# A change to a kernel

A Trainium2 kernel in Tile. Each change is traced through the code before it is run; then its result is given, and at the end why.

## The inputs

The reference program's inputs, by name, type and shape:

~~~text
L0_attn_x: float32 [16, 256, 128]
L0_attn_W_in: float32 [128, 256]
L0_attn_conv_x_w: float32 [4, 1, 128]
L0_attn_conv_x_b: float32 [128]
L0_attn_conv_z_w: float32 [4, 1, 128]
L0_attn_conv_z_b: float32 [128]
L0_attn_W_xdbl: float32 [128, 96]
L0_attn_W_dt: float32 [64, 128]
L0_attn_inv_dt: float32 [128]
L0_attn_D: float32 [128]
L0_attn_W_out: float32 [256, 128]
L0_attn_b_out: float32 [128]
L0_ffn_Wqkv: float32 [6, 128, 3072]
L0_ffn_q_scale: float32 [6, 64]
L0_ffn_k_scale: float32 [6, 64]
L0_ffn_Wo: float32 [6, 1024, 128]
L0_ffn_ln_g: float32 [6, 128]
L0_ffn_ln_b: float32 [6, 128]
L0_ffn_W1: float32 [6, 128, 682]
L0_ffn_b1: float32 [6, 682]
L0_ffn_W2: float32 [6, 341, 128]
L0_ffn_b2: float32 [6, 128]
~~~

## The kernel

This version passes the check below.

~~~python
from contextlib import ExitStack
import concourse.bass as bass
import concourse.tile as tile
from concourse import mybir
from concourse._compat import with_exitstack
from concourse.masks import make_identity
FP = mybir.dt.float32
BF = mybir.dt.bfloat16
AF = mybir.ActivationFunctionType
ALU = mybir.AluOpType
AX = mybir.AxisListType
B, L, DM = 16, 256, 128
NT = B * L
DEPTH = 6
H, DH, W = 16, 64, 32
NP = H // 2
DI = 341
CH = [(0, 128), (128, 128), (256, DI - 256)]
NS, DTR = 16, 64
G = 512
NG = NT // G
NB = L // 128
VW = DH + 1
@with_exitstack
def tile_kernel(ctx: ExitStack, tc: tile.TileContext, a, out):
    nc = tc.nc
    PSUM = bass.MemoryType.PSUM
    const = ctx.enter_context(tc.tile_pool(name="const", bufs=1))
    wts = ctx.enter_context(tc.tile_pool(name="wts", bufs=1))
    p = ctx.enter_context(tc.tile_pool(name="at", bufs=1))
    ff = ctx.enter_context(tc.tile_pool(name="ff", bufs=1))
    mb = ctx.enter_context(tc.tile_pool(name="mb", bufs=1))
    ps = ctx.enter_context(tc.tile_pool(name="ps", bufs=3, space=PSUM))
    ps1 = ctx.enter_context(tc.tile_pool(name="ps1", bufs=2, space=PSUM))
    def psum(name):
        return ps.tile([128, 1024], FP, name=name, tag="ps")
    def bank(name):
        return ps1.tile([128, G], FP, name=name, tag="ps1")
    xT = const.tile([128, B, L + 1], FP, name="xT")
    nc.gpsimd.memset(xT[64:128, :, 0:1], 0.0)
    halves = ((slice(0, 64), 0), (slice(64, 128), 1))
    sT = const.tile([128, NT], FP, name="sT")
    x_rows = a["x"].rearrange("(n p) d -> p n d", p=128)
    out_rows = out.rearrange("(n p) d -> p n d", p=128)
    ident = const.tile([128, 128], FP, name="ident")
    make_identity(nc, ident)
    mhalf = const.tile([128, 2 * H], FP, name="mhalf")
    nc.gpsimd.memset(mhalf, -0.5)
    mask_f = p.tile([128, 2, 64], FP, name="mask_f")
    nc.gpsimd.dma_start(out=mask_f, in_=a["mask"])
    mask = const.tile([128, 2, 64], BF, name="mask")
    nc.vector.tensor_copy(mask, mask_f)
    ident_h = const.tile([128, 128], BF, name="ident_h")
    nc.vector.tensor_copy(ident_h, ident)
    rot = const.tile([128, NB, 4, DH], FP, name="rot")
    nc.gpsimd.dma_start(out=rot, in_=a["rot"])
    lnp = const.tile([128, 2, DEPTH], FP, name="lnp")
    nc.gpsimd.dma_start(out=lnp, in_=a["ln"])
    b1 = const.tile([128, DEPTH, 6], FP, name="b1")
    nc.gpsimd.dma_start(out=b1, in_=a["b1"])
    b2 = const.tile([128, DEPTH], FP, name="b2")
    nc.gpsimd.dma_start(out=b2, in_=a["b2"])
    w_in = const.tile([128, 2 * DM], FP, name="w_in")
    nc.gpsimd.dma_start(out=w_in, in_=a["W_in"])
    w_xd = const.tile([128, DTR + 2 * NS], FP, name="w_xd")
    nc.gpsimd.dma_start(out=w_xd, in_=a["W_xdbl"])
    w_dt = const.tile([DTR, DM], FP, name="w_dt")
    nc.gpsimd.dma_start(out=w_dt, in_=a["W_dt"])
    w_out = const.tile([128, 2, DM], FP, name="w_out")
    nc.gpsimd.dma_start(out=w_out, in_=a["W_out"].rearrange("(c p) m -> p c m", p=128))
    mp = const.tile([128, 13], FP, name="mp")
    nc.gpsimd.dma_start(out=mp, in_=a["mp"])
    wqkv_of, wo_of, ffw_of, tab_of = {}, {}, {}, {}
    def load_wqkv(layer, i):
        w = wts.tile([128, H * DH], FP, name=f"wqkv{i}")
        nc.sync.dma_start(out=w, in_=a["Wqkv"][layer, :, i * 1024 : (i + 1) * 1024])
        wqkv_of[layer, i] = w
    def load_wo(layer):
        wo = wts.tile([128, NP, DM], FP, name="wo")
        nc.sync.dma_start(out=wo, in_=a["Wo"][layer].rearrange("(c p) m -> p c m", p=128))
        wo_of[layer] = wo
    def load_ffn_weights(layer):
        w1 = wts.tile([128, 2 * DI], FP, name="w1")
        nc.sync.dma_start(out=w1, in_=a["W1"][layer])
        w2 = wts.tile([128, 3, DM], FP, name="w2")
        for c, (c0, n) in enumerate(CH):
            nc.sync.dma_start(out=w2[0:n, c, :], in_=a["W2"][layer, c0 : c0 + n, :])
        ffw_of[layer] = w1, w2
    def load_tab(layer):
        qks = wts.tile([128, 4 * DH], FP, name="qks", bufs=2)
        nc.gpsimd.dma_start(out=qks, in_=a["qks"][layer].partition_broadcast(128))
        tab = wts.tile([128, NB, 4 * DH], FP, name="tab", bufs=2)
        nc.vector.tensor_tensor(
            tab,
            rot.rearrange("p n f d -> p n (f d)"),
            qks.unsqueeze(1).to_broadcast([128, NB, 4 * DH]),
            ALU.mult,
        )
        tab_of[layer] = tab
    def row_stats(pool, xt):
        mv = pool.tile([128, 4, 2], FP, name="mv", bufs=2)
        for i in range(4):
            st = pool.tile([128, 6], FP, name="st", bufs=2)
            nc.vector.bn_stats(st, xt[:, i, :])
            nc.vector.bn_aggr(mv[:, i, :], st)
        rstd = pool.tile([128, 4], FP, name="rstd", bufs=2)
        nc.vector.tensor_scalar_add(rstd, mv[:, :, 1], 1e-5)
        nc.gpsimd.tensor_tensor(rstd, rstd, mhalf[:, 0:4], ALU.pow)
        return mv, rstd
    def row_norm(xt, mv, rstd, name):
        pt = bank(name)
        for i in range(4):
            nc.vector.tensor_scalar(
                xt[:, i, :], xt[:, i, :], mv[:, i, 0:1], rstd[:, i : i + 1],
                ALU.subtract, ALU.mult,
            )
            nc.tensor.transpose(pt[:, i * 128 : (i + 1) * 128], xt[:, i, :], ident)
        return pt
    def load_rows(pool, g, name):
        xt = pool.tile([128, 4, DM], FP, name=name)
        nc.sync.dma_start(out=xt, in_=x_rows[:, 4 * g : 4 * g + 4, :])
        return xt
    def first_norm(g):
        xt = load_rows(ff, g, "xt")
        pt = row_norm(xt, *row_stats(ff, xt), "pt1")
        for hh, o in halves:
            nc.scalar.copy(
                xT[hh, 2 * g : 2 * g + 2, o : o + L], pt[hh].rearrange("p (s t) -> p s t", s=2)
            )
    def scan_branch():
        for g in range(NG):
            xt = load_rows(mb, g, "xt_")
            yield
            stats = row_stats(mb, xt)
            yield
            pt = row_norm(xt, *stats, "pt1")
            xg = mb.tile([128, G], FP, name="xg")
            nc.scalar.copy(xg, pt)
            yield
            cvs = []
            for half in range(2):
                pz = bank("pz")
                nc.tensor.matmul(
                    pz, w_in[:, half * 128 : (half + 1) * 128], xg, start=True, stop=True
                )
                pad = mb.tile([128, 2, L + 3], FP, name="pad")
                nc.gpsimd.memset(pad[:, :, 0:1], 0.0)
                nc.gpsimd.memset(pad[:, :, L + 1 : L + 3], 0.0)
                nc.scalar.copy(pad[:, :, 1 : L + 1], pz.rearrange("p (s t) -> p s t", s=2))
                cv = mb.tile([128, 2, L], FP, name=f"cv{half}")
                k0 = 5 * half
                nc.vector.tensor_scalar(
                    cv, pad[:, :, 0:L], mp[:, k0 : k0 + 1], mp[:, k0 + 4 : k0 + 5],
                    ALU.mult, ALU.add,
                )
                for k in range(1, 4):
                    nc.vector.scalar_tensor_tensor(
                        cv, pad[:, :, k : k + L], mp[:, k0 + k : k0 + k + 1], cv,
                        ALU.mult, ALU.add,
                    )
                cvs.append(cv.rearrange("p s t -> p (s t)"))
                yield
            for cv in cvs:
                nc.scalar.activation(cv, cv, AF.Silu)
            u, z = cvs
            yield
            pl = bank("pl")
            nc.tensor.matmul(pl[0:DTR], w_xd[:, 0:DTR], u, start=True, stop=True)
            low = mb.tile([DTR, G], FP, name="w")
            nc.scalar.copy(low, pl[0:DTR])
            yield
            pd = bank("pd")
            nc.tensor.matmul(pd, w_dt, low, start=True, stop=True)
            delta = v = mb.tile([128, G], FP, name="v")
            nc.vector.tensor_scalar(v, pd, mp[:, 10:11], mp[:, 10:11], ALU.add, ALU.add)
            e = mb.tile([128, G], FP, name="e")
            nc.scalar.activation(e, v, AF.Abs)
            nc.scalar.activation(e, e, AF.Exp, scale=-1.0)
            yield
            w = mb.tile([128, G], FP, name="w")
            nc.vector.tensor_scalar_add(w, e, 2.0)
            nc.vector.reciprocal(w, w)
            yield
            nc.gpsimd.tensor_tensor(w, w, e, ALU.mult)
            w2_ = e
            nc.gpsimd.tensor_tensor(w2_, w, w, ALU.mult)
            yield
            q = mb.tile([128, G], FP, name="q")
            nc.vector.tensor_scalar_mul(q, w2_, 1.0 / 17.0)
            for k in range(7, 0, -1):
                nc.vector.scalar_tensor_tensor(
                    q, q, 1.0 / (2 * k + 1), w2_, ALU.add, ALU.mult
                )
                if k == 4:
                    yield
            yield
            nc.vector.scalar_tensor_tensor(q, q, 1.0, w, ALU.add, ALU.mult)
            nc.vector.tensor_scalar_max(v, v, 0.0)
            nc.vector.scalar_tensor_tensor(delta, q, 2.0, v, ALU.mult, ALU.add)
            du = mb.tile([128, G], FP, name="du")
            nc.vector.tensor_tensor(du, delta, u, ALU.mult)
            nc.gpsimd.memset(delta[:, L : L + 1], 1e30)
            y = mb.tile([128, G], FP, name="xg")
            nc.vector.tensor_scalar_mul(y, u, mp[:, 11:12])
            yield
            for n in range(NS):
                pb, pc = bank("pb"), bank("pc")
                for to, col in ((pb, DTR + n), (pc, DTR + NS + n)):
                    nc.tensor.matmul(
                        to, w_xd[:, col : col + 1].to_broadcast([128, 128]), u,
                        start=True, stop=True,
                    )
                dA = mb.tile([128, G], FP, name="dA", bufs=2)
                nc.scalar.activation(dA, delta, AF.Exp, scale=-float(n + 1))
                dBu = mb.tile([128, G], FP, name="dBu")
                nc.vector.tensor_tensor(dBu, pb, du, ALU.mult)
                hs = mb.tile([128, G], FP, name="hs", bufs=2)
                nc.vector.tensor_tensor_scan(hs, dA, dBu, 0.0, ALU.mult, ALU.add)
                nc.vector.tensor_tensor(hs, pc, hs, ALU.mult)
                nc.gpsimd.tensor_tensor(y, y, hs, ALU.add)
                yield
            po = bank("po")
            nc.tensor.matmul(po, w_out[:, 0, :], y, start=True, stop=False)
            nc.tensor.matmul(po, w_out[:, 1, :], z, start=False, stop=True)
            nc.scalar.activation(
                sT[:, g * G : (g + 1) * G], po, AF.Identity, bias=mp[:, 12:13]
            )
            yield
    def feed_forward(layer, g):
        if g == 0:
            load_ffn_weights(layer)
        w1, w2 = ffw_of[layer]
        pt = bank("pt1")
        for i in range(4):
            c0 = (i % NB) * 128
            nc.tensor.transpose(
                pt[:, i * 128 : (i + 1) * 128], xT[:, 2 * g + i // NB, c0 : c0 + 128], ident
            )
        xt = ff.tile([128, 4, DM], FP, name="xt")
        nc.scalar.copy(xt, pt.rearrange("p (n d) -> p n d", n=4))
        stats = row_stats(ff, xt)
        yield
        pt = row_norm(xt, *stats, "pt1")
        xn = ff.tile([128, G], FP, name="xn")
        nc.scalar.activation(
            xn, pt, AF.Identity,
            bias=lnp[:, 1, layer : layer + 1], scale=lnp[:, 0, layer : layer + 1],
        )
        yield
        u = ff.tile([128, 3, G], FP, name="u")
        for c, (c0, n) in enumerate(CH):
            ph = psum("ph")
            for i in range(2):
                nc.tensor.matmul(
                    ph[0:n, i * G : (i + 1) * G],
                    w1[:, i * DI + c0 : i * DI + c0 + n],
                    xn,
                    start=True,
                    stop=True,
                )
            gl = ff.tile([128, G], FP, name="gl", bufs=2)
            nc.scalar.activation(
                gl[0:n], ph[0:n, G : 2 * G], AF.Gelu, bias=b1[0:n, layer, 3 + c : 4 + c]
            )
            nc.vector.scalar_tensor_tensor(
                u[0:n, c, :],
                ph[0:n, 0:G],
                b1[0:n, layer, c : c + 1],
                gl[0:n],
                ALU.add,
                ALU.mult,
            )
        yield
        po = bank("po")
        for c, (c0, n) in enumerate(CH):
            nc.tensor.matmul(po, w2[0:n, c, :], u[0:n, c, :], start=(c == 0), stop=(c == 2))
        for hh, o in halves:
            res = xT[hh, 2 * g : 2 * g + 2, o : o + L]
            nc.vector.scalar_tensor_tensor(
                res,
                po[hh].rearrange("p (s t) -> p s t", s=2),
                b2[hh, layer : layer + 1],
                res,
                ALU.add,
                ALU.add,
            )
        if layer == DEPTH - 1:
            ending.append(g)
    def end(g):
        xr = load_rows(ff, g, "xr")
        sg = ff.tile([128, 2, L], FP, name="xn")
        for hh, o in halves:
            nc.scalar.activation(sg[hh], xT[hh, 2 * g : 2 * g + 2, o : o + L], AF.Silu)
        sg = sg.rearrange("p s t -> p (s t)")
        nc.vector.tensor_tensor(sg, sg, sT[:, g * G : (g + 1) * G], ALU.mult)
        pt = bank("pt1")
        for i in range(4):
            cc = slice(i * 128, (i + 1) * 128)
            nc.tensor.transpose(pt[:, cc], sg[:, cc], ident)
        nc.vector.tensor_tensor(xr, pt.rearrange("p (n d) -> p n d", n=4), xr, ALU.add)
        nc.sync.dma_start(out=out_rows[:, 4 * g : 4 * g + 4, :], in_=xr)
    BL = B * NB
    blocks = [dict(layer=n // BL, s=n % BL // NB, blk=n % NB) for n in range(DEPTH * BL)]
    kT_of = {}
    def project(n, i):
        b = blocks[n]
        layer, s, blk = b["layer"], b["s"], b["blk"]
        if n % BL == 0:
            load_wqkv(layer, i)
            if i == 0:
                load_tab(layer)
        wq = wqkv_of[layer, i]
        xb = xT[:, s, blk * 128 : (blk + 1) * 128]
        pq = psum("pq")
        for c in range(2):
            cc = slice(c * 512, (c + 1) * 512)
            nc.tensor.matmul(pq[:, cc], xb, wq[:, cc], start=True, stop=True)
        if i == 2:
            return values(n, pq)
        sq = p.tile([128, 1024], FP, name="sq", bufs=2)
        nc.scalar.activation(sq, pq, AF.Square)
        tab = tab_of[layer]
        cos = tab[:, blk, 2 * i * DH : (2 * i + 1) * DH]
        sin = tab[:, blk, (2 * i + 1) * DH : (2 * i + 2) * DH]
        t1 = p.tile([128, 1024], FP, name="t1", bufs=5)
        nc.vector.tensor_tensor(
            t1.rearrange("p (h d) -> p h d", h=H),
            pq.rearrange("p (h d) -> p h d", h=H),
            cos.unsqueeze(1).to_broadcast([128, H, DH]),
            ALU.mult,
        )
        t2 = p.tile([128, 1024], FP, name="t2")
        nc.vector.tensor_tensor(
            t2.rearrange("p (h f d) -> p h f d", h=H, f=2),
            pq.rearrange("p (h f d) -> p h f d", h=H, f=2)[:, :, ::-1, :],
            sin.rearrange("p (f d) -> p f d", f=2)
            .unsqueeze(1)
            .to_broadcast([128, H, 2, DH // 2]),
            ALU.mult,
        )
        nc.gpsimd.tensor_tensor(t1, t1, t2, ALU.add)
        b.setdefault("sq", []).append(sq)
        b.setdefault("qk", []).append(t1)
    def values(n, pq):
        b = blocks[n]
        blk = b["blk"]
        vt = b["vt"] = p.tile([128, 2, NP * VW], FP, name="vt", bufs=2)
        v4 = vt.rearrange("p r (c d) -> p r c d", c=NP)
        nc.gpsimd.memset(v4[:, :, :, DH : DH + 1], 1.0)
        nc.scalar.copy(
            v4[:, :, :, 0:DH].rearrange("p r c d -> p c r d"),
            pq.rearrange("p (c r d) -> p c r d", c=NP, r=2),
        )
        v2 = b["v2"] = p.tile([128, 4, NP * VW], FP, name="v2", bufs=2)
        for r in range(2):
            o = r * 64
            if blk == 0:
                nc.gpsimd.memset(v2[o : o + W, 0, :], 0.0)
            else:
                before = blocks[n - 1]["vt"]
                nc.sync.dma_start(out=v2[o : o + W, 0, :], in_=before[96:128, r, :])
            nc.sync.dma_start(out=v2[o + W : o + 64, 0, :], in_=vt[0:W, r, :])
            for j in range(1, 4):
                nc.sync.dma_start(
                    out=v2[o : o + 64, j, :], in_=vt[W * (j - 1) : W * (j + 1), r, :]
                )
    def scale(n):
        b = blocks[n]
        ss = p.tile([128, 2 * H], FP, name="ss", bufs=2)
        for i in range(2):
            nc.vector.tensor_reduce(
                ss[:, i * H : (i + 1) * H],
                b["sq"][i].rearrange("p (h d) -> p h d", h=H),
                AX.X,
                ALU.add,
            )
        rn = p.tile([128, 2 * H], FP, name="rn", bufs=2)
        nc.vector.tensor_scalar_max(ss, ss, 1e-24)
        nc.gpsimd.tensor_tensor(rn, ss, mhalf, ALU.pow)
        for i in range(2):
            t3 = b["qk"][i].rearrange("p (h d) -> p h d", h=H)
            nc.gpsimd.tensor_tensor(
                t3,
                t3,
                rn[:, i * H : (i + 1) * H].unsqueeze(2).to_broadcast([128, H, DH]),
                ALU.mult,
            )
    def transposed(to, of):
        pt = psum("pt")
        for c in range(NP):
            cc = slice(c * 128, (c + 1) * 128)
            nc.tensor.transpose(pt[:, cc], of[:, cc], ident)
        nc.scalar.copy(to, pt.rearrange("p (c t) -> p c t", c=NP))
    def turn(n):
        b = blocks[n]
        s, blk = (b["layer"], b["s"]), b["blk"]
        if blk == 0:
            kT_of[s] = p.tile([128, NP, W + L], FP, name="kT", bufs=2)
            nc.gpsimd.memset(kT_of[s][:, :, 0:W], 0.0)
        b["kT"] = kT_of[s]
        b["qT"] = p.tile([128, NP, 128], FP, name="qT")
        for i in range(2):
            to = b["qT"] if i == 0 else b["kT"][:, :, W + blk * 128 : W + (blk + 1) * 128]
            transposed(to, b["qk"][i])
    def score(n):
        b = blocks[n]
        blk, qT, kT = b["blk"], b["qT"], b["kT"]
        pscore = psum("pscore")
        sc4 = pscore.rearrange("p (r c k) -> p r c k", r=2, c=NP)
        m = mask[:, 0 if blk == 0 else 1, :]
        for r in range(2):
            nc.tensor.matmul(
                sc4[:, r],
                ident_h,
                m.unsqueeze(1).to_broadcast([128, NP, 64]),
                start=True,
                stop=False,
                skip_group_check=True,
            )
        for c in range(NP):
            for j in range(4):
                jj = slice(j * W, (j + 1) * W)
                k0 = blk * 128 + j * W
                for r in range(2):
                    rr = slice(r * 64, (r + 1) * 64)
                    nc.tensor.matmul(
                        sc4[jj, r, c, :],
                        qT[rr, c, jj],
                        kT[rr, c, k0 : k0 + 64],
                        start=False,
                        stop=True,
                        skip_group_check=True,
                    )
        top = p.tile([128, H], FP, name="top", bufs=2)
        nc.vector.tensor_reduce(top, pscore.rearrange("p (h k) -> p h k", h=H), AX.X, ALU.max)
        at = b["at"] = p.tile([128, 1024], FP, name="at")
        nc.vector.tensor_tensor(
            at.rearrange("p (c r k) -> p r c k", c=NP, r=2),
            sc4,
            top.rearrange("p (r c) -> p r c", r=2).unsqueeze(3).to_broadcast([128, 2, NP, 64]),
            ALU.subtract,
        )
        nc.scalar.activation(at, at, AF.Exp, scale=8.0)
    def turn_weights(n):
        b = blocks[n]
        b["aT"] = p.tile([128, NP, 128], FP, name="aT")
        transposed(b["aT"], b["at"])
    def attend(n):
        b = blocks[n]
        aT, v2 = b["aT"], b["v2"]
        b["o"] = p.tile([128, 1024], FP, name="o")
        o5 = b["o"].rearrange("p (b c r d) -> p r b c d", b=2, c=4, r=2)
        den = p.tile([128, 2, 2, 4], FP, name="den", bufs=2)
        for r in range(2):
            rr = slice(r * 64, (r + 1) * 64)
            pav = psum("pav")
            av4 = pav.rearrange("p (b x) -> p b x", b=2)[:, :, 0 : 4 * VW].rearrange(
                "p b (c d) -> p b c d", c=4
            )
            for c in range(NP):
                for j in range(4):
                    jj = slice(j * W, (j + 1) * W)
                    nc.tensor.matmul(
                        av4[jj, c // 4, c % 4, :],
                        aT[rr, c, jj],
                        v2[rr, j, c * VW : (c + 1) * VW],
                        start=True,
                        stop=True,
                    )
            nc.vector.reciprocal(den[:, r].unsqueeze(3), av4[:, :, :, DH : DH + 1])
            nc.vector.tensor_tensor(
                o5[:, r],
                av4[:, :, :, 0:DH],
                den[:, r].unsqueeze(3).to_broadcast([128, 2, 4, DH]),
                ALU.mult,
            )
    def turn_out(n):
        b = blocks[n]
        b["oT"] = p.tile([128, NP, 128], FP, name="oT")
        transposed(b["oT"], b["o"])
    def close(n):
        b = blocks[n]
        if n % BL == 0:
            load_wo(b["layer"])
        wo = wo_of[b["layer"]]
        pw = bank("pw")
        for c in range(NP):
            nc.tensor.matmul(
                pw[:, 0:128],
                wo[:, c, :],
                b["oT"][:, c, :],
                start=(c == 0),
                stop=(c == NP - 1),
            )
        t0 = b["blk"] * 128
        for hh, o in halves:
            res = xT[hh, b["s"], t0 + o : t0 + o + 128]
            nc.vector.tensor_tensor(res, pw[hh, 0:128], res, ALU.add)
    scan, feeds, ending = scan_branch(), [], []
    def feed():
        if feeds:
            try:
                next(feeds[0])
            except StopIteration:
                feeds.pop(0)
    last = DEPTH * BL - 1
    for n in range(-3, last + 1):
        if -3 <= n <= 4:
            first_norm(n + 3)
        def do(step, ahead, *args):
            if 0 <= n + ahead <= last:
                step(n + ahead, *args)
        do(turn_weights, 0)
        do(score, 1)
        do(project, 3, 0)
        do(attend, 0)
        for _ in range(2 if n % 12 == 0 else 1):
            next(scan, None)
        do(project, 3, 1)
        do(turn_out, 0)
        do(project, 1, 2)
        do(turn, 2)
        feed()
        do(close, 0)
        do(scale, 3)
        if n >= 0 and n % 4 == 3:
            feeds.append(feed_forward(blocks[n]["layer"], n % BL // 4))
    for _ in scan:
        pass
    while feeds:
        feed()
    for g in ending:
        end(g)
def _constants():
    import numpy as np
    f = np.float32
    row, key = np.arange(128)[:, None] % W, np.arange(64)[None, :]
    seen = (key >= row) & (key <= row + W)
    first = seen & ((np.arange(128)[:, None] >= W) | (key >= W))
    mask = np.where(np.stack([first, seen], 1), f(0), f(-1e30)).astype(f)
    half = np.arange(0, DH, 2, dtype=f)
    inv_freq = f(1) / f(10000) ** (half / f(DH))
    t = np.arange(L, dtype=f)
    freqs = t[:, None] * inv_freq[None, :]
    freqs = np.concatenate([freqs, freqs], -1)
    base = (half + f(0.4 * DH)) / f(1.4 * DH)
    power = (t - f(L // 2)) / f(W // 2)
    scale = base[None, :] ** power[:, None]
    scale = np.concatenate([scale, scale], -1)
    cos, sin = np.cos(freqs), np.sin(freqs)
    sin = np.concatenate([-sin[:, : DH // 2], sin[:, DH // 2 :]], -1)
    inv = f(1) / scale
    rot = np.stack([cos * scale, sin * scale, cos * inv, sin * inv], 1).astype(f)
    rot = rot.reshape(NB, 128, 4, DH).transpose(1, 0, 2, 3)
    return np.ascontiguousarray(mask), np.ascontiguousarray(rot)
def _laid_out(i):
    import numpy as np
    def n(name):
        return np.asarray(i[name])
    mask, rot = _constants()
    qs, ks = n("L0_ffn_q_scale"), n("L0_ffn_k_scale")
    def halves_swapped(s):
        return np.concatenate([s[:, DH // 2 :], s[:, : DH // 2]], -1)
    b1 = np.zeros((128, DEPTH, 6), np.float32)
    for part in range(2):
        for c, (c0, m) in enumerate(CH):
            at = part * DI + c0
            b1[:m, :, 3 * part + c] = n("L0_ffn_b1")[:, at : at + m].T
    mp = [n("L0_attn_conv_x_w")[:, 0, :].T, n("L0_attn_conv_x_b")[:, None]]
    mp += [n("L0_attn_conv_z_w")[:, 0, :].T, n("L0_attn_conv_z_b")[:, None]]
    mp += [n(f"L0_attn_{k}")[:, None] for k in ("inv_dt", "D", "b_out")]
    arrays = {
        "x": n("L0_attn_x").reshape(NT, DM),
        "W_in": n("L0_attn_W_in"),
        "W_xdbl": n("L0_attn_W_xdbl"),
        "W_dt": n("L0_attn_W_dt"),
        "W_out": n("L0_attn_W_out"),
        "mp": np.concatenate(mp, 1),
        "Wqkv": n("L0_ffn_Wqkv"),
        "Wo": n("L0_ffn_Wo"),
        "W1": n("L0_ffn_W1"),
        "W2": n("L0_ffn_W2"),
        "qks": np.concatenate([qs, halves_swapped(qs), ks, halves_swapped(ks)], 1),
        "ln": np.stack([n("L0_ffn_ln_g").T, n("L0_ffn_ln_b").T], 1),
        "b1": b1,
        "b2": n("L0_ffn_b2").T,
        "mask": mask,
        "rot": rot,
    }
    return {k: np.ascontiguousarray(v) for k, v in arrays.items()}
def kernel(**inputs):
    import concourse.bacc as bacc
    from concourse.bass_utils import run_bass_kernel_spmd as run
    nc = bacc.Bacc("TRN2", target_bir_lowering=False, num_devices=1)
    arrays = _laid_out(inputs)
    aps = {
        k: nc.dram_tensor(f"in_{k}", v.shape, mybir.dt.from_np(v.dtype), kind="ExternalInput").ap()
        for k, v in arrays.items()
    }
    out = nc.dram_tensor("out", (NT, DM), FP, kind="ExternalOutput").ap()
    with tile.TileContext(nc) as tc:
        tile_kernel(tc, aps, out)
    r = run(nc, [{f"in_{k}": v for k, v in arrays.items()}], core_ids=[0])
    return r.results[0]["out"].reshape(B, L, DM)
~~~

## The check

Each version is built for the chip and then run in the instruction-level simulator with its race detector on. The run must end, and the outputs must be finite and agree with the reference within bounds. A version can fail by a data race, a semaphore race, a deadlock, NaN or inf, wrong values, a read of memory that it has not written, or a refusal by the build. The simulator fills memory that was never written with NaN and refuses most reads of bytes that still belong to an earlier tile. Tile gives a tile its slot at its first write; tiles of one tag take their slots in the order in which the code first writes them, while other ready work may be reordered; a deadlock over slots is found when the kernel is built.

## Change 1, to the kernel above

~~~diff
--- before.py
+++ after.py
@@ -20,7 +20,6 @@
 G = 512
 NG = NT // G
 NB = L // 128
-VW = DH + 1
 @with_exitstack
 def tile_kernel(ctx: ExitStack, tc: tile.TileContext, a, out):
     nc = tc.nc
@@ -30,12 +29,15 @@
     p = ctx.enter_context(tc.tile_pool(name="at", bufs=1))
     ff = ctx.enter_context(tc.tile_pool(name="ff", bufs=1))
     mb = ctx.enter_context(tc.tile_pool(name="mb", bufs=1))
-    ps = ctx.enter_context(tc.tile_pool(name="ps", bufs=3, space=PSUM))
-    ps1 = ctx.enter_context(tc.tile_pool(name="ps1", bufs=2, space=PSUM))
-    def psum(name):
-        return ps.tile([128, 1024], FP, name=name, tag="ps")
+    psx = ctx.enter_context(tc.tile_pool(name="psx", bufs=2, space=PSUM))
+    psy = ctx.enter_context(tc.tile_pool(name="psy", bufs=1, space=PSUM))
+    psz = ctx.enter_context(tc.tile_pool(name="psz", bufs=2, space=PSUM))
+    def two_x(name):
+        return psx.tile([128, 1024], FP, name=name, tag="x")
+    def two_y(name):
+        return psy.tile([128, 1024], FP, name=name, tag="y")
     def bank(name):
-        return ps1.tile([128, G], FP, name=name, tag="ps1")
+        return psz.tile([128, G], FP, name=name, tag="z")
     xT = const.tile([128, B, L + 1], FP, name="xT")
     nc.gpsimd.memset(xT[64:128, :, 0:1], 0.0)
     halves = ((slice(0, 64), 0), (slice(64, 128), 1))
@@ -108,12 +110,17 @@
         nc.gpsimd.tensor_tensor(rstd, rstd, mhalf[:, 0:4], ALU.pow)
         return mv, rstd
     def row_norm(xt, mv, rstd, name):
-        pt = bank(name)
+        normed(xt, mv, rstd)
+        return turned(xt, name)
+    def normed(xt, mv, rstd):
         for i in range(4):
             nc.vector.tensor_scalar(
                 xt[:, i, :], xt[:, i, :], mv[:, i, 0:1], rstd[:, i : i + 1],
                 ALU.subtract, ALU.mult,
             )
+    def turned(xt, name):
+        pt = bank(name)
+        for i in range(4):
             nc.tensor.transpose(pt[:, i * 128 : (i + 1) * 128], xt[:, i, :], ident)
         return pt
     def load_rows(pool, g, name):
@@ -240,16 +247,19 @@
         nc.scalar.copy(xt, pt.rearrange("p (n d) -> p n d", n=4))
         stats = row_stats(ff, xt)
         yield
-        pt = row_norm(xt, *stats, "pt1")
+        normed(xt, *stats)
+        yield
+        pt = turned(xt, "pt1")
         xn = ff.tile([128, G], FP, name="xn")
         nc.scalar.activation(
             xn, pt, AF.Identity,
             bias=lnp[:, 1, layer : layer + 1], scale=lnp[:, 0, layer : layer + 1],
         )
         yield
+        yield
         u = ff.tile([128, 3, G], FP, name="u")
         for c, (c0, n) in enumerate(CH):
-            ph = psum("ph")
+            ph = two_y("ph") if c == 1 else two_x("ph")
             for i in range(2):
                 nc.tensor.matmul(
                     ph[0:n, i * G : (i + 1) * G],
@@ -270,6 +280,7 @@
                 ALU.add,
                 ALU.mult,
             )
+        yield
         yield
         po = bank("po")
         for c, (c0, n) in enumerate(CH):
@@ -286,6 +297,7 @@
             )
         if layer == DEPTH - 1:
             ending.append(g)
+        yield
     def end(g):
         xr = load_rows(ff, g, "xr")
         sg = ff.tile([128, 2, L], FP, name="xn")
@@ -301,8 +313,14 @@
         nc.sync.dma_start(out=out_rows[:, 4 * g : 4 * g + 4, :], in_=xr)
     BL = B * NB
     blocks = [dict(layer=n // BL, s=n % BL // NB, blk=n % NB) for n in range(DEPTH * BL)]
-    kT_of = {}
-    def project(n, i):
+    vts = [const.tile([128, 2, NP, DH], FP, name=f"vt{i}") for i in range(NB)]
+    v2s = [const.tile([128, 4, NP * DH], FP, name=f"v2{i}") for i in range(NB)]
+    kTs = [const.tile([128, NP, W + L], FP, name=f"kT{i}") for i in range(2)]
+    for o in (0, 64):
+        nc.gpsimd.memset(v2s[0][o : o + W, 0, :], 0.0)
+    for t in kTs:
+        nc.gpsimd.memset(t[:, :, 0:W], 0.0)
+    def product(n, i, pq):
         b = blocks[n]
         layer, s, blk = b["layer"], b["s"], b["blk"]
         if n % BL == 0:
@@ -311,25 +329,29 @@
                 load_tab(layer)
         wq = wqkv_of[layer, i]
         xb = xT[:, s, blk * 128 : (blk + 1) * 128]
-        pq = psum("pq")
         for c in range(2):
             cc = slice(c * 512, (c + 1) * 512)
             nc.tensor.matmul(pq[:, cc], xb, wq[:, cc], start=True, stop=True)
-        if i == 2:
-            return values(n, pq)
+        return pq
+    def project(n, i):
+        pq = blocks[n]["pq"] = product(n, i, two_x("pq"))
         sq = p.tile([128, 1024], FP, name="sq", bufs=2)
         nc.scalar.activation(sq, pq, AF.Square)
-        tab = tab_of[layer]
+        blocks[n].setdefault("sq", []).append(sq)
+    def rotate(n, i):
+        b = blocks[n]
+        blk, pq = b["blk"], b["pq"]
+        tab = tab_of[b["layer"]]
         cos = tab[:, blk, 2 * i * DH : (2 * i + 1) * DH]
         sin = tab[:, blk, (2 * i + 1) * DH : (2 * i + 2) * DH]
-        t1 = p.tile([128, 1024], FP, name="t1", bufs=5)
+        t1 = p.tile([128, 1024], FP, name="t1", bufs=4)
         nc.vector.tensor_tensor(
             t1.rearrange("p (h d) -> p h d", h=H),
             pq.rearrange("p (h d) -> p h d", h=H),
             cos.unsqueeze(1).to_broadcast([128, H, DH]),
             ALU.mult,
         )
-        t2 = p.tile([128, 1024], FP, name="t2")
+        t2 = p.tile([128, 1024], FP, name="t2", bufs=2)
         nc.vector.tensor_tensor(
             t2.rearrange("p (h f d) -> p h f d", h=H, f=2),
             pq.rearrange("p (h f d) -> p h f d", h=H, f=2)[:, :, ::-1, :],
@@ -339,25 +361,22 @@
             ALU.mult,
         )
         nc.gpsimd.tensor_tensor(t1, t1, t2, ALU.add)
-        b.setdefault("sq", []).append(sq)
         b.setdefault("qk", []).append(t1)
-    def values(n, pq):
+    def values(n):
         b = blocks[n]
         blk = b["blk"]
-        vt = b["vt"] = p.tile([128, 2, NP * VW], FP, name="vt", bufs=2)
-        v4 = vt.rearrange("p r (c d) -> p r c d", c=NP)
-        nc.gpsimd.memset(v4[:, :, :, DH : DH + 1], 1.0)
+        pq = product(n, 2, two_x("pq"))
+        vt = vts[blk]
         nc.scalar.copy(
-            v4[:, :, :, 0:DH].rearrange("p r c d -> p c r d"),
+            vt.rearrange("p r c d -> p c r d"),
             pq.rearrange("p (c r d) -> p c r d", c=NP, r=2),
         )
-        v2 = b["v2"] = p.tile([128, 4, NP * VW], FP, name="v2", bufs=2)
+        vt = vt.rearrange("p r c d -> p r (c d)")
+        v2 = v2s[blk]
         for r in range(2):
             o = r * 64
-            if blk == 0:
-                nc.gpsimd.memset(v2[o : o + W, 0, :], 0.0)
-            else:
-                before = blocks[n - 1]["vt"]
+            if blk:
+                before = vts[blk - 1].rearrange("p r c d -> p r (c d)")
                 nc.sync.dma_start(out=v2[o : o + W, 0, :], in_=before[96:128, r, :])
             nc.sync.dma_start(out=v2[o + W : o + 64, 0, :], in_=vt[0:W, r, :])
             for j in range(1, 4):
@@ -374,39 +393,30 @@
                 AX.X,
                 ALU.add,
             )
-        rn = p.tile([128, 2 * H], FP, name="rn", bufs=2)
+        rn = b["rn"] = p.tile([128, 2 * H], FP, name="rn", bufs=3)
         nc.vector.tensor_scalar_max(ss, ss, 1e-24)
         nc.gpsimd.tensor_tensor(rn, ss, mhalf, ALU.pow)
-        for i in range(2):
-            t3 = b["qk"][i].rearrange("p (h d) -> p h d", h=H)
-            nc.gpsimd.tensor_tensor(
-                t3,
-                t3,
-                rn[:, i * H : (i + 1) * H].unsqueeze(2).to_broadcast([128, H, DH]),
-                ALU.mult,
-            )
-    def transposed(to, of):
-        pt = psum("pt")
+        t3 = b["qk"][1].rearrange("p (h d) -> p h d", h=H)
+        nc.gpsimd.tensor_tensor(
+            t3, t3, rn[:, H : 2 * H].unsqueeze(2).to_broadcast([128, H, DH]), ALU.mult
+        )
+    def transposed(to, of, pt):
         for c in range(NP):
             cc = slice(c * 128, (c + 1) * 128)
             nc.tensor.transpose(pt[:, cc], of[:, cc], ident)
         nc.scalar.copy(to, pt.rearrange("p (c t) -> p c t", c=NP))
     def turn(n):
         b = blocks[n]
-        s, blk = (b["layer"], b["s"]), b["blk"]
-        if blk == 0:
-            kT_of[s] = p.tile([128, NP, W + L], FP, name="kT", bufs=2)
-            nc.gpsimd.memset(kT_of[s][:, :, 0:W], 0.0)
-        b["kT"] = kT_of[s]
-        b["qT"] = p.tile([128, NP, 128], FP, name="qT")
-        for i in range(2):
-            to = b["qT"] if i == 0 else b["kT"][:, :, W + blk * 128 : W + (blk + 1) * 128]
-            transposed(to, b["qk"][i])
+        blk = b["blk"]
+        kT = b["kT"] = kTs[b["s"] % 2]
+        qT = b["qT"] = p.tile([128, NP, 128], FP, name="qT")
+        transposed(qT, b["qk"][0], two_y("pt"))
+        transposed(kT[:, :, W + blk * 128 : W + (blk + 1) * 128], b["qk"][1], two_x("pt"))
     def score(n):
         b = blocks[n]
         blk, qT, kT = b["blk"], b["qT"], b["kT"]
-        pscore = psum("pscore")
-        sc4 = pscore.rearrange("p (r c k) -> p r c k", r=2, c=NP)
+        pscore = two_y("pscore")
+        sc4 = b["sc4"] = pscore.rearrange("p (r c k) -> p r c k", r=2, c=NP)
         m = mask[:, 0 if blk == 0 else 1, :]
         for r in range(2):
             nc.tensor.matmul(
@@ -431,53 +441,62 @@
                         stop=True,
                         skip_group_check=True,
                     )
-        top = p.tile([128, H], FP, name="top", bufs=2)
-        nc.vector.tensor_reduce(top, pscore.rearrange("p (h k) -> p h k", h=H), AX.X, ALU.max)
+        top = p.tile([128, 2, NP], FP, name="top", bufs=2)
+        nc.vector.tensor_reduce(
+            top.rearrange("p r c -> p (r c)"),
+            pscore.rearrange("p (h k) -> p h k", h=H),
+            AX.X,
+            ALU.max,
+        )
+        nb = b["nb"] = p.tile([128, 2, NP], FP, name="nb", bufs=2)
+        nc.vector.scalar_tensor_tensor(
+            nb, top, -1.0, b["rn"][:, 0:H].rearrange("p (c r) -> p r c", r=2),
+            ALU.mult, ALU.mult,
+        )
+    def soften(n):
+        b = blocks[n]
         at = b["at"] = p.tile([128, 1024], FP, name="at")
-        nc.vector.tensor_tensor(
-            at.rearrange("p (c r k) -> p r c k", c=NP, r=2),
-            sc4,
-            top.rearrange("p (r c) -> p r c", r=2).unsqueeze(3).to_broadcast([128, 2, NP, 64]),
-            ALU.subtract,
-        )
-        nc.scalar.activation(at, at, AF.Exp, scale=8.0)
+        den = p.tile([128, 2, NP], FP, name="den", bufs=2)
+        for h in range(H):
+            c, r = h // 2, h % 2
+            nc.scalar.activation(
+                at[:, h * 64 : (h + 1) * 64], b["sc4"][:, r, c, :], AF.Exp,
+                bias=b["nb"][:, r, c : c + 1], scale=b["rn"][:, h : h + 1],
+                accum_out=den[:, r, c : c + 1],
+            )
+        b["den"] = p.tile([128, 2, NP], FP, name="rden", bufs=2)
+        nc.vector.reciprocal(b["den"], den)
     def turn_weights(n):
         b = blocks[n]
         b["aT"] = p.tile([128, NP, 128], FP, name="aT")
-        transposed(b["aT"], b["at"])
+        transposed(b["aT"], b["at"], two_x("pt"))
     def attend(n):
         b = blocks[n]
-        aT, v2 = b["aT"], b["v2"]
-        b["o"] = p.tile([128, 1024], FP, name="o")
-        o5 = b["o"].rearrange("p (b c r d) -> p r b c d", b=2, c=4, r=2)
-        den = p.tile([128, 2, 2, 4], FP, name="den", bufs=2)
-        for r in range(2):
-            rr = slice(r * 64, (r + 1) * 64)
-            pav = psum("pav")
-            av4 = pav.rearrange("p (b x) -> p b x", b=2)[:, :, 0 : 4 * VW].rearrange(
-                "p b (c d) -> p b c d", c=4
-            )
-            for c in range(NP):
-                for j in range(4):
-                    jj = slice(j * W, (j + 1) * W)
+        aT, v2 = b["aT"], v2s[b["blk"]]
+        o = b["o"] = p.tile([128, 1024], FP, name="o")
+        pav = two_x("pav").rearrange("p (r c d) -> p r c d", r=2, c=NP)
+        for c in range(NP):
+            for j in range(4):
+                jj = slice(j * W, (j + 1) * W)
+                for r in range(2):
+                    rr = slice(r * 64, (r + 1) * 64)
                     nc.tensor.matmul(
-                        av4[jj, c // 4, c % 4, :],
+                        pav[jj, r, c, :],
                         aT[rr, c, jj],
-                        v2[rr, j, c * VW : (c + 1) * VW],
+                        v2[rr, j, c * DH : (c + 1) * DH],
                         start=True,
                         stop=True,
                     )
-            nc.vector.reciprocal(den[:, r].unsqueeze(3), av4[:, :, :, DH : DH + 1])
-            nc.vector.tensor_tensor(
-                o5[:, r],
-                av4[:, :, :, 0:DH],
-                den[:, r].unsqueeze(3).to_broadcast([128, 2, 4, DH]),
-                ALU.mult,
-            )
+        nc.vector.tensor_tensor(
+            o.rearrange("p (c r d) -> p r c d", c=NP, r=2),
+            pav,
+            b["den"].unsqueeze(3).to_broadcast([128, 2, NP, DH]),
+            ALU.mult,
+        )
     def turn_out(n):
         b = blocks[n]
         b["oT"] = p.tile([128, NP, 128], FP, name="oT")
-        transposed(b["oT"], b["o"])
+        transposed(b["oT"], b["o"], two_y("pt"))
     def close(n):
         b = blocks[n]
         if n % BL == 0:
@@ -496,6 +515,7 @@
         for hh, o in halves:
             res = xT[hh, b["s"], t0 + o : t0 + o + 128]
             nc.vector.tensor_tensor(res, pw[hh, 0:128], res, ALU.add)
+        blocks[n] = None
     scan, feeds, ending = scan_branch(), [], []
     def feed():
         if feeds:
@@ -504,33 +524,43 @@
             except StopIteration:
                 feeds.pop(0)
     last = DEPTH * BL - 1
-    for n in range(-3, last + 1):
-        if -3 <= n <= 4:
-            first_norm(n + 3)
-        def do(step, ahead, *args):
-            if 0 <= n + ahead <= last:
-                step(n + ahead, *args)
-        do(turn_weights, 0)
-        do(score, 1)
-        do(project, 3, 0)
-        do(attend, 0)
-        for _ in range(2 if n % 12 == 0 else 1):
+    with tc.manual_schedule():
+        for g in range(2):
+            first_norm(g)
+        for n in range(-3, last + 1):
+            if 0 <= n + 3 <= 5:
+                first_norm(n + 5)
+            def do(step, ahead, *args):
+                if 0 <= n + ahead <= last:
+                    step(n + ahead, *args)
+            do(scale, 2)
+            do(turn_weights, 0)
+            do(score, 1)
+            do(project, 3, 0)
+            do(soften, 1)
+            do(rotate, 3, 0)
+            do(attend, 0)
             next(scan, None)
-        do(project, 3, 1)
-        do(turn_out, 0)
-        do(project, 1, 2)
-        do(turn, 2)
-        feed()
-        do(close, 0)
-        do(scale, 3)
-        if n >= 0 and n % 4 == 3:
-            feeds.append(feed_forward(blocks[n]["layer"], n % BL // 4))
-    for _ in scan:
-        pass
-    while feeds:
-        feed()
-    for g in ending:
-        end(g)
+            feed()
+            do(project, 3, 1)
+            do(rotate, 3, 1)
+            do(turn_out, 0)
+            do(values, 1)
+            do(turn, 2)
+            feed()
+            if n % 4 == 0:
+                next(scan, None)
+            do(close, 0)
+            if ending:
+                end(ending.pop(0))
+            if n >= 0 and n % 4 == 3:
+                feeds.append(feed_forward(n // BL, n % BL // 4))
+        for _ in scan:
+            pass
+        while feeds:
+            feed()
+        for g in ending:
+            end(g)
 def _constants():
     import numpy as np
     f = np.float32
@@ -550,6 +580,7 @@
     cos, sin = np.cos(freqs), np.sin(freqs)
     sin = np.concatenate([-sin[:, : DH // 2], sin[:, DH // 2 :]], -1)
     inv = f(1) / scale
+    inv = f(8) * inv
     rot = np.stack([cos * scale, sin * scale, cos * inv, sin * inv], 1).astype(f)
     rot = rot.reshape(NB, 128, 4, DH).transpose(1, 0, 2, 3)
     return np.ascontiguousarray(mask), np.ascontiguousarray(rot)
~~~

### Trace

1. Hunks in order.
 - `VW` goes: V loses its ones column.
 - PSUM pools become `psx` (2 slots of 2 banks), `psy` (1 of 2), `psz` (2 of 1).
 - `row_norm` splits into `normed` and `turned`.
 - `feed_forward` gains yields; its middle `ph` uses tag y.
 - `vts`, `v2s`, `kTs` become fixed `const` tiles, with zeroing done once.
 - `project` splits into `product`, `project`, `rotate`, `values`; `t1` drops to 4 slots, `t2` rises to 2.
 - `scale` normalises only K; `rn` has 3 slots.
 - `score`, `soften`: q's norm moves into the exp's scale and bias; row sums come from `accum_out`.
 - `attend` uses one `pav`.
 - The main loop runs under `tc.manual_schedule()`, with `end` inside it; `inv` is multiplied by 8.

2. PSUM space: 2·2 + 1·2 + 2·1 = 8 banks of 2 KiB, exactly the eight that exist.

3. SBUF space, in bytes per partition, padded to 32. The `const` tiles without the new ones: 39296. New: `vts` 8192, `v2s` 16384, `kTs` 18432, so `const` is 82304. `wts` is 26816, `ff` 16576, `mb` 30944. `at`: mask_f 512, sq 8192, t1 16384, t2 8192, ss 256, rn 384, qT/at/aT/o/oT 20480, top, nb, den, rden 512, sum 54912. Total 211552, against about 208 KiB usable, which the Trainium skill's SBUF page gives for trn2. The earlier total is also 211552: `at` was 97920, and 54912 + 43008 = 97920. It fits, with about 1,200 to spare.

4. Does the x tag lock up in written order? Trip n: `turn_weights` (read at once by its copy), `project(n+3,0)`, held until `rotate(n+3,0)`, then `attend`'s `pav`, the feed's `ph`, `project(n+3,1)` with its `rotate`, `values`, and `turn`'s second tile. Between `project` and `rotate` only `soften` intervenes, and it takes no x tile. Every last reader is written before the next tile needing that slot.

5. Tag y has one slot. `pscore` is written in `score(n+1)` and last read in `soften(n+1)`; only `project` lies between. Afterwards come `ph` (c == 1), `turn_out` and `turn`, each evacuated in place. In the z tag, `pb, pc` are both read before the yield, as are `pz`, `pl`, `pd`. No cycle arises in PSUM.

6. SBUF slots. `t1`: on entering trip n block n+2 holds two; `rotate(n+3,0/1)` makes four; `turn(n+2)` frees two. Four suffice. `sq`: two from trip n, consumed by `do(scale, 2)` at the head of trip n+1, before the next `project`. `rden`: `soften(n+1)` writes while `attend(n)` still has to read, so two are live and two exist. `rn` is read by `score` and `soften` a trip after `scale`, with three slots. `at` is read by `turn_weights(n)` before `soften(n+1)` writes. `qT` is read by `score(n+1)` before `turn(n+2)` writes. All counts hold.

7. First trips: n=-3 projects block 0 from groups normalised by `first_norm(0)`; n=-2 runs `scale(0)` and `turn(0)`; n=-1 runs `score(0)`, `soften(0)`, `values(0)`; n=0 attends. Groups 2 to 7 arrive at n=-3..2, ahead of their blocks. Every `b[...]` key exists before its read. `blocks[n] = None` follows the block's last use, and `feed_forward(n // BL, ...)` no longer needs it.

8. Are fixed buffers overwritten too early? `values(n+1)` writes `v2s[(n+1)%2]`, whose last reader was `attend(n-1)`. For an odd block, `vts[0]` still holds the preceding block. The zeros at `v2s[0][o : o + W, 0, :]` survive because `if blk:` guards the only other writer. In `kTs`, copies start at column W, so the zero prefix stays; a buffer returns after two sequences, when its scores are done. Even were an overlap in time possible, Tile tracks those accesses.

9. Softmax algebra. K's table carries 8; `sq` comes from unrotated `pq`, so the norms are unchanged. Raw score S has max `top`; `nb = -top*rn_q`, and exp(rn·S + nb) equals the old exp(8(s−max)), rn being positive. `rn` viewed as `"p (c r) -> p r c"` matches h = 2c + r, which `soften` uses for `at`, `bias` and `scale`. Masked entries are near -1e30 times rn and exp gives 0; the self key is always unmasked, so the sum is near 1 or more. The ScalarE pages allow pointer scale and bias, PSUM input and an accumulator output summed along the free dimension.

10. `attend`: `pav` is [128, 2, 8, 64], so r selects a whole 512-float bank. The interleaved r = 0 and r = 1 matmuls use different row halves. Could they meet in a bank? The PSUM page warns of two row tiles in one bank; here each half has its own. Every matmul starts and stops its own group with K=64, so cleared bits lose no sum. The VectorE multiply takes only one PSUM input.

11. Feed timing. Eight calls per group, two per trip, so a feed appended at n=4g+3 writes its residual at call 7 (trip 4g+7) and finishes at call 8. Group 7 of layer 0 ends at trip 35; its first reader in layer 1, block 60, is projected at trip 57. Layer 1's g == 0 feed starts at 36, after the old `w1` is finished with. Tags `xt` and `xn` never serve two feeds; `first_norm` stops at n=2 and the first feed starts at n=4.

12. `end` now runs before the scan is drained: is `sT` written? A group takes 30 scan calls (13 before the states, 16 states, 1 output), 240 in all. end(0) falls at trip 167, after 171 + 42 = 213 calls; group 6 at trip 191 needs 210 of 243. Group 7 is ended after the drain. All `sT` columns precede their reads.

13. The shifted residual: `close(n)` writes column 128 of the upper half, which block n+1 reads. `values(n+1)` and the q/k projections still precede `close(n)`, as before, so Q, K and V see the same state.

14. The printed lines do not show what `manual_schedule` does inside. If it keeps the written order, each wait points to an earlier instruction, including the sync-queue weight loads, so no cycle can close.

15. Weighing: no fault was found. The riskiest new access is the early `sT` read in `end`, closed by the extra `next(scan, None)` at `n % 4 == 0` and the 213-call count. The remaining risk is the unseen scheduler mode and the tight SBUF total. The forecast is a pass.

Verdict before the run: it passes the check (chance of passing: 86 in 100).

### Result

The version passed the check.

## Why change 1 passed

A near version failed with a data race:

~~~text
PsumBankConflict: PSUM bank conflict (core 0): PE WRITE(pav2_675) and the earlier PE WRITE(pav2_675) both use PSUM bank 7, partitions 0-31, and nothing orders them: the earlier instruction is PE instruction #221 and engine PE is only synchronized with PE instructions through #150. PSUM collision: two Tensor Engine matmuls from different row tiles (stationary operands at SBUF partitions 0 and 64, tiling mode 64x32) write the same PSUM bank quadrant (partitions 0-31 and 0-31) without ordering. The PE array runs different row tiles of one tiling mode concurrently; on trn2 this is NRT error 1004 (PSUM_COLLISION) at 4 or more fp32 columns per matmul and silently wrong sums at 1-2 columns.
[cut]
~~~

From that version to this one (the hunks that bear on the fault; 3 others are left out):

~~~diff
--- before.py
+++ after.py
@@ -460,4 +457,5 @@
         b = blocks[n]
         at = b["at"] = p.tile([128, 1024], FP, name="at")
+        den = p.tile([128, 2, NP], FP, name="den", bufs=2)
         for h in range(H):
             c, r = h // 2, h % 2
@@ -465,5 +463,8 @@
                 at[:, h * 64 : (h + 1) * 64], b["sc4"][:, r, c, :], AF.Exp,
                 bias=b["nb"][:, r, c : c + 1], scale=b["rn"][:, h : h + 1],
-            )
+                accum_out=den[:, r, c : c + 1],
+            )
+        b["den"] = p.tile([128, 2, NP], FP, name="rden", bufs=2)
+        nc.vector.reciprocal(b["den"], den)
     def turn_weights(n):
         b = blocks[n]
@@ -474,36 +475,21 @@
         aT, v2 = b["aT"], v2s[b["blk"]]
         o = b["o"] = p.tile([128, 1024], FP, name="o")
-        den = p.tile([128, H], FP, name="den", bufs=2)
-        pav, pav2 = two_x("pav"), bank("pav2")
-        av = pav.rearrange("p (b x) -> p b x", b=2)[:, :, 0 : 7 * VW].rearrange(
-            "p b (c d) -> p b c d", c=7
-        )
-        av2 = pav2[:, 0 : 2 * VW].rearrange("p (c d) -> p c d", c=2)
-        for c in (7, 0, 1, 2, 3, 4, 5, 6):
+        pav = two_x("pav").rearrange("p (r c d) -> p r c d", r=2, c=NP)
+        for c in range(NP):
             for j in range(4):
                 jj = slice(j * W, (j + 1) * W)
                 for r in range(2):
                     rr = slice(r * 64, (r + 1) * 64)
-                    h = 2 * c + r
                     nc.tensor.matmul(
-                        av2[jj, h - 14, :] if h >= 14 else av[jj, h // 7, h % 7, :],
+                        pav[jj, r, c, :],
                         aT[rr, c, jj],
-                        v2[rr, j, c * VW : (c + 1) * VW],
+                        v2[rr, j, c * DH : (c + 1) * DH],
                         start=True,
                         stop=True,
                     )
-        nc.vector.reciprocal(den[:, 14:16].unsqueeze(2), av2[:, :, DH : DH + 1])
         nc.vector.tensor_tensor(
-            o[:, 896:1024].rearrange("p (c d) -> p c d", c=2),
-            av2[:, :, 0:DH],
-            den[:, 14:16].unsqueeze(2).to_broadcast([128, 2, DH]),
-            ALU.mult,
-        )
-        den4 = den[:, 0:14].rearrange("p (b c) -> p b c", b=2).unsqueeze(3)
-        nc.vector.reciprocal(den4, av[:, :, :, DH : DH + 1])
-        nc.vector.tensor_tensor(
-            o[:, 0:896].rearrange("p (b c d) -> p b c d", b=2, c=7),
-            av[:, :, :, 0:DH],
-            den4.to_broadcast([128, 2, 7, DH]),
+            o.rearrange("p (c r d) -> p r c d", c=NP, r=2),
+            pav,
+            b["den"].unsqueeze(3).to_broadcast([128, 2, NP, DH]),
             ALU.mult,
         )
~~~

The likeliest break is `attend`. For each `c` and `j` it issues an r = 0 and an r = 1 matmul back to back, with operands at partitions 0 and 64: two row tiles, which the PE array runs concurrently. What keeps them apart is `pav = two_x("pav").rearrange("p (r c d) -> p r c d", r=2, c=NP)`. Each r covers 8·64 = 512 fp32, exactly one 2 KiB bank, so the row tiles never share one.

The near version indexed by head: `av2[jj, h - 14, :] if h >= 14 else av[jj, h // 7, h % 7, :]`, with h = 2c + r. For c = 7, heads 14 and 15 both wrote `pav2`. The message names those writes: stationary operands at partitions 0 and 64, one quadrant of bank 7, unordered. `av` mixed both parities as well; no run shows that conflict.

A bank per r needs 64 columns per head, since 8·65 = 520 exceeds 512. The row sum therefore left the matmul for `accum_out=den[:, r, c : c + 1]`. The kernel before the change gave each r its own `psum("pav")`.

The rule, that different row tiles must not write one bank quadrant at the same time, is in the message and on the Trainium skill's PSUM page.

On a chip. No chip run of this version is shown, and a pass in the simulator leaves that open.

The trace in hindsight. The forecast was right. Step 10 decided it: "each half has its own" bank, recounted as 2·8·64 fp32, 512 per r.

Step 15 says the `sT` read is closed by "the 213-call count". It is: the 213 calls made by trip 167 already exceed the 210 that groups 0 to 6 need together. The tightest case is group 6 at trip 191: 195 + 48 = 243 calls against 210, and without the extra `next(scan, None)` only 195. Step 12 had the 210 and the 243. Step 15 ranked this read above `attend`, where the near version failed.

Recounted and sound: 211552 bytes in step 3, the slots of steps 4 to 6, eight feed calls in step 11.

Step 14 rests on left-out lines (`manual_schedule`); the pass settles that doubt and the SBUF fit for this build and simulator.

To carry over. When a change repacks the PSUM output of matmuls whose operands start at different partition halves, work out the bank of each output for each half, and check that two unordered row tiles of one tiling mode never write the same bank and quadrant.
